# Low-rank path rebuilt in plain fp32: overlapped A transpose on VectorE, and a four-tile z reduction spread over ScalarE, VectorE and GpSimd

A Trainium2 kernel in raw Bass, reviewed for correctness before it was run.

## The reference

~~~python
import numpy as np
import jax
import jax.numpy as jnp
def _softmax(x, axis=-1):
    return jax.nn.softmax(x, axis=axis)
def _gelu(x):
    return jax.nn.gelu(x, approximate=True)
def _silu(x):
    return jax.nn.silu(x)
def _sigmoid(x):
    return jax.nn.sigmoid(x)
def _layernorm(x, axis=-1, eps=1e-05):
    m = jnp.mean(x, axis=axis, keepdims=True)
    v = jnp.var(x, axis=axis, keepdims=True)
    return (x - m) / jnp.sqrt(v + eps)
def _scatter_add(tgt, idx, src, axis=0):
    return tgt.at[idx].add(src)
def _segment_sum(src, seg, n):
    return jax.ops.segment_sum(src, seg, n)
kernel_name = 'mk_cond_resid_d2_seqx_r2_7e80f1'
def setup_inputs(seed: int=0):
    np.random.seed(seed)
    _w = jnp.asarray
    def _rec_inputs():
        import jax
        import jax.numpy as jnp
        _rk = jax.random.key(seed)
        x = -7.109e-05 + 0.9999 * jax.random.normal(jax.random.fold_in(_rk, 1), (64, 128, 2048), jnp.float32)
        _lenS = 128 - jax.random.randint(jax.random.fold_in(_rk, 7), (64,), 0, max(1, 128 // 4) + 1, jnp.int32)
        _lenS2 = 128 - jax.random.randint(jax.random.fold_in(_rk, 8), (64,), 0, max(1, 128 // 4) + 1, jnp.int32)
        itok_B_0_15 = jax.random.randint(jax.random.fold_in(_rk, 11), (64,), 0, 16, jnp.int32)
        itok_B_4_50 = jax.random.randint(jax.random.fold_in(_rk, 12), (64,), 4, 51, jnp.int32)
        return (x, itok_B_0_15, itok_B_4_50)
    x, itok_B_0_15, itok_B_4_50 = _rec_inputs()
    def _L0_cond_setup():
        import jax, jax.numpy as jnp
        import numpy as np
        NUM_CONDITIONS = 16
        IN_CH = 128
        OUT_CH = 128
        B = 64
        T = 2048
        key = jax.random.key(seed)
        k_x, k_w, k_c = jax.random.split(key, 3)
        x = jax.random.normal(k_x, (B, IN_CH, T), dtype=jnp.float32)
        bound = float(np.sqrt(6.0 / IN_CH))
        weights = jax.random.uniform(k_w, (NUM_CONDITIONS, IN_CH, OUT_CH), dtype=jnp.float32, minval=-bound, maxval=bound)
        condition = jax.random.randint(k_c, (B,), 0, NUM_CONDITIONS, dtype=jnp.int64)
        return {'x': x, 'weights': weights, 'condition': condition}
    _L0_cond_all = _L0_cond_setup()
    _L0_cond_in = {k: v for k, v in _L0_cond_all.items() if k in ('weights',)}
    del _L0_cond_all
    def _L1_cond_setup():
        import jax, jax.numpy as jnp
        import numpy as np
        RANK = 16
        ALPHA = 16.0
        SCALING = ALPHA / RANK
        key = jax.random.key(seed)
        k1, k2, k3, k4 = jax.random.split(key, 4)
        batch, n_tok, d_in, d_out, n_adapters, rank = (8, 1024, 2048, 2048, 64, RANK)
        x = jax.random.normal(k1, (batch, n_tok, d_in), dtype=jnp.float32)
        A = jax.random.normal(k2, (n_adapters, d_out, rank), dtype=jnp.float32) * 0.02
        B = jax.random.normal(k3, (n_adapters, rank, d_in), dtype=jnp.float32)
        adapter_ids = jax.random.randint(k4, (batch,), 0, n_adapters, dtype=jnp.int32)
        return {'x': x, 'A': A, 'B': B, 'adapter_ids': adapter_ids}
    _L1_cond_all = _L1_cond_setup()
    _L1_cond_in = {k: v for k, v in _L1_cond_all.items() if k in ('A', 'B')}
    del _L1_cond_all
    return {'x': x, 'itok_B_0_15': itok_B_0_15, 'itok_B_4_50': itok_B_4_50, 'L0_cond_weights': _L0_cond_in['weights'], 'L1_cond_A': _L1_cond_in['A'], 'L1_cond_B': _L1_cond_in['B']}
def reference(x, itok_B_0_15, itok_B_4_50, L0_cond_weights, L1_cond_A, L1_cond_B):
    import jax
    import jax.numpy as jnp
    def _L0_cond_ref(x, weights, condition):
        import jax, jax.numpy as jnp
        import numpy as np
        NUM_CONDITIONS = 16
        IN_CH = 128
        OUT_CH = 128
        B = 64
        T = 2048
        W = weights[condition]
        return jnp.einsum('bct,bcd->bdt', x, W)
    def _L1_cond_ref(x, A, B, adapter_ids):
        import jax, jax.numpy as jnp
        import numpy as np
        RANK = 16
        ALPHA = 16.0
        SCALING = ALPHA / RANK
        B_req = B[adapter_ids]
        A_req = A[adapter_ids]
        Bx = jnp.einsum('bni,bri->bnr', x, B_req)
        out = jnp.einsum('bnr,bor->bno', Bx, A_req)
        return out * SCALING
    x = x + _L0_cond_ref(x, L0_cond_weights, itok_B_0_15)
    x = x + _L1_cond_ref(x, L1_cond_A, L1_cond_B, itok_B_4_50)
    return x
_drawn_inputs = setup_inputs
def setup_inputs(seed=0):
    import zlib
    import numpy as np
    out = dict(_drawn_inputs(seed))
    spreads = {}
    factors = {}
    for name, (base, spread) in spreads.items():
        noise = np.random.default_rng([zlib.crc32(name.encode()), seed]).standard_normal(out[name].shape)
        drawn = base * np.exp(spread * noise) if base else spread * noise
        out[name] = jnp.asarray(drawn.astype(out[name].dtype))
    for name, factor in factors.items():
        out[name] = (out[name] * factor).astype(out[name].dtype)
    return out
~~~

## The kernel before

This version passed the check below.

~~~python
from contextlib import ExitStack
import concourse.bass as bass
from concourse import mybir
F32 = mybir.dt.float32
F32R = mybir.dt.float32r
I32 = mybir.dt.int32
ALU = mybir.AluOpType
AX = mybir.AxisListType
P = 128
BATCHES, CHANNELS, TIME = 64, 128, 2048
CONDITIONS = 16
RANK = 16
HL = 2 * RANK
TILE = 32
CHUNKS = TIME // P
UNITS = 4
IN_UNIT = CHUNKS // UNITS
UNIT = IN_UNIT * P
BLOCK = 32
QUADS = P // BLOCK
JS = UNIT // BLOCK
BANK_OF = (0, 1, 2, 0)
BODY = 4
TURNS = BATCHES // BODY
def live(count):
    return not (isinstance(count, int) and count <= 0)
def exists(k, last):
    return not (last and k >= BODY)
def begun(b):
    return not (isinstance(b, int) and b < 0)
def cond_lora_residual(nc, x, cond_ids, adapter_ids, weights, lora, out):
    with ExitStack() as ctx:
        def sbuf(name, shape, dtype=F32):
            return ctx.enter_context(nc.sbuf_tensor(name, shape, dtype))
        def psum(name):
            return ctx.enter_context(nc.psum_tensor(name, [P, UNIT], F32))
        def sem(name):
            return ctx.enter_context(nc.semaphore(name))
        ident = sbuf("ident", [P, P])
        spread = sbuf("spread", [P, P // RANK, RANK])
        w_all = sbuf("w_all", [P, CONDITIONS, P])
        ids = sbuf("ids", [1, 2, BATCHES], I32)
        w_first = [sbuf(f"w_first{k}", [P, P]) for k in range(2)]
        x_in = [sbuf(f"x_in{k}", [P, TIME]) for k in range(BODY)]
        x_out = [sbuf(f"x_out{k}", [P, TIME]) for k in range(BODY)]
        m_sel = [sbuf(f"m_sel{k}", [P, P]) for k in range(BODY)]
        ab_in = [sbuf(f"ab_in{k}", [P, (CHUNKS + JS) * RANK]) for k in range(BODY)]
        a_hl = [sbuf(f"a_hl{i}", [P, JS, HL], F32R) for i in range(2)]
        at_turn = sbuf("at_turn", [P, JS, BLOCK])
        at = [sbuf(f"at{i}", [P, JS, BLOCK], F32R) for i in range(2)]
        ft = [[sbuf(f"ft{i}{u}", [P, UNIT]) for u in range(UNITS)] for i in range(BODY)]
        z_t = sbuf("z_t", [P, P])
        g_hi = sbuf("g_hi", [P, P], F32R)
        g_lo = sbuf("g_lo", [P, P], F32R)
        f_bank = [psum(f"f_bank{i}") for i in range(max(BANK_OF) + 1)]
        low_bank = [psum(f"low_bank{u}") for u in range(UNITS)]
        zg_bank = psum("zg_bank")
        z_ps = zg_bank[:, 0:P]
        g_ps = zg_bank[:, P:2 * P]
        ids_in = sem("ids_in")
        w_in = sem("w_in")
        w_first_in = [sem(f"w_first_in{k}") for k in range(2)]
        first_loaded = [sem(f"first_loaded{u}") for u in range(UNITS)]
        x_loaded = [sem(f"x_loaded{k}") for k in range(BODY)]
        ab_loaded = [sem(f"ab_loaded{k}") for k in range(BODY)]
        stored = [sem(f"stored{k}") for k in range(BODY)]
        ident_zeroed = sem("ident_zeroed")
        ident_made = sem("ident_made")
        constants_made = sem("constants_made")
        m_picked = sem("m_picked")
        a_rounded = sem("a_rounded")
        a_split = sem("a_split")
        a_turned = sem("a_turned")
        at_made = sem("at_made")
        f_made = sem("f_made")
        copied = sem("copied")
        z_done = sem("z_done")
        z_joined = sem("z_joined")
        g_done = sem("g_done")
        g_rounded = sem("g_rounded")
        g_split = sem("g_split")
        low_done = sem("low_done")
        added = sem("added")
        def raw_a(k):
            return ab_in[k][:, CHUNKS * RANK:].rearrange("p (j r) -> p j r", r=RANK)
        block = ctx.enter_context(nc.Block())
        @block.sync
        def _(sp):
            def adapter_of(b):
                return sp.value_load(ids[0:1, 1, bass.ds(b, 1)], min_val=0, max_val=lora.shape[0] - 1)
            def load_x(k, b):
                sp.dma_start(x_in[k][:], x[b]).then_inc(x_loaded[k], 16)
            def load_ab(k, adapter):
                sp.dma_start(ab_in[k][:], lora[adapter]).then_inc(ab_loaded[k], 16)
            sp.dma_start(ids[0:1, 0, :], cond_ids).then_inc(ids_in, 16)
            sp.dma_start(ids[0:1, 1, :], adapter_ids).then_inc(ids_in, 16)
            for u in range(UNITS):
                cols = slice(UNIT * u, UNIT * (u + 1))
                sp.dma_start(x_in[0][:, cols], x[0, :, cols]).then_inc(first_loaded[u], 16)
            sp.wait_ge(ids_in, 32)
            for k in range(2):
                cond = sp.value_load(ids[0:1, 0, k:k + 1], min_val=0, max_val=CONDITIONS - 1)
                sp.dma_start(w_first[k][:], weights[cond]).then_inc(w_first_in[k], 16)
                load_ab(k, adapter_of(k))
                if k == 0:
                    load_x(1, 1)
            sp.dma_start(w_all[:], weights.rearrange("m c d -> c m d")).then_inc(w_in, 16)
            for k in range(2, BODY):
                load_x(k, k)
                load_ab(k, adapter_of(k))
            def turn(q, last):
                for k in range(BODY):
                    b = BODY * q + k
                    if not last:
                        sp.wait_ge(f_made, UNITS * (b + 1))
                        load_x(k, b + BODY)
                    if begun(b - 1) and exists(k + BODY - 1, last):
                        adapter = adapter_of(b + BODY - 1)
                        sp.wait_ge(z_done, b)
                        sp.wait_ge(a_split, b)
                        load_ab((k - 1) % BODY, adapter)
                    if begun(b - 2):
                        sp.wait_ge(added, UNITS * (b - 1))
                        sp.dma_start(out[b - 2], x_out[(k - 2) % BODY][:]).then_inc(stored[(k - 2) % BODY], 16)
            turn(0, False)
            with sp.Fori(1, TURNS - 1) as q:
                turn(q, False)
            turn(TURNS - 1, True)
            for b in (BATCHES - 2, BATCHES - 1):
                for u in range(UNITS):
                    cols = slice(UNIT * u, UNIT * (u + 1))
                    sp.wait_ge(added, UNITS * b + u + 1)
                    sp.dma_start(out[b, :, cols], x_out[b % BODY][:, cols]).then_inc(stored[b % BODY], 16)
            for k in range(BODY):
                sp.wait_ge(stored[k], 16 * (TURNS if k < BODY - 2 else TURNS - 1 + UNITS))
        @block.gpsimd
        def _(pool):
            nc.gpsimd.memset(ident[:], 0.0).then_inc(ident_zeroed, 1)
            pool.wait_ge(ident_zeroed, 1)
            nc.gpsimd.affine_select(out=ident[:], in_=ident[:], compare_op=ALU.not_equal, fill=1.0, base=0,
                                    pattern=[[-1, P]], channel_multiplier=1).then_inc(ident_made, 1)
            def pick_m(k, b):
                cond = pool.value_load(ids[0:1, 0, bass.ds(b, 1)], min_val=0, max_val=CONDITIONS - 1)
                nc.gpsimd.tensor_tensor(m_sel[k][:], w_all[:, cond, :], ident[:], ALU.add).then_inc(m_picked, 1)
            def round_a(k):
                nc.gpsimd.tensor_copy(a_hl[k % 2][:, :, 0:RANK], raw_a(k)).then_inc(a_rounded, 1)
            def rest_of_a(k, b):
                pool.wait_ge(a_rounded, b + 1)
                nc.gpsimd.tensor_tensor(a_hl[k % 2][:, :, RANK:HL], raw_a(k), a_hl[k % 2][:, :, 0:RANK],
                                        ALU.subtract).then_inc(a_split, 1)
            def place_at(k):
                nc.gpsimd.tensor_copy(at[k % 2][:], at_turn[:]).then_inc(at_made, 1)
            pool.wait_ge(ids_in, 32)
            pool.wait_ge(ident_made, 1)
            for k in range(2):
                pool.wait_ge(w_first_in[k], 16)
                nc.gpsimd.tensor_tensor(m_sel[k][:], w_first[k][:], ident[:], ALU.add).then_inc(m_picked, 1)
            pool.wait_ge(ab_loaded[0], 16)
            round_a(0)
            rest_of_a(0, 0)
            pool.wait_ge(w_in, 16)
            pick_m(2, 2)
            def turn(q, last):
                for k in range(BODY):
                    b = BODY * q + k
                    if exists(k + 3, last):
                        if live(b):
                            pool.wait_ge(f_made, UNITS * b)
                    if exists(k + 1, last):
                        if live(b):
                            pool.wait_ge(a_turned, b)
                        pool.wait_ge(ab_loaded[(k + 1) % BODY], 16 * (q + (k + 1) // BODY + 1))
                    if exists(k + 3, last):
                        pick_m((k + 3) % BODY, b + 3)
                    if exists(k + 1, last):
                        round_a((k + 1) % BODY)
                        pool.wait_ge(a_turned, b + 1)
                        if live(b - 1):
                            pool.wait_ge(low_done, b - 1)
                        rest_of_a((k + 1) % BODY, b + 1)
                        place_at(k)
                if last:
                    pool.wait_ge(a_turned, BATCHES)
                    pool.wait_ge(low_done, BATCHES - 2)
                    place_at(BODY - 1)
            turn(0, False)
            with pool.Fori(1, TURNS - 1) as q:
                turn(q, False)
            turn(TURNS - 1, True)
        @block.scalar
        def _(act):
            def copy_unit(k, u, b):
                act.wait_ge(f_made, UNITS * b + u + 1)
                nc.scalar.copy(ft[k][u][:], f_bank[BANK_OF[u]][:]).then_inc(copied, 1)
            def turn(q, last):
                for k in range(BODY):
                    b = BODY * q + k
                    if live(q):
                        act.wait_ge(added, UNITS * (b - BODY + 1))
                    for u in range(UNITS):
                        copy_unit(k, u, b)
            turn(0, False)
            with act.Fori(1, TURNS) as q:
                turn(q, False)
        @block.vector
        def _(dve):
            def add_unit(k, u):
                nc.vector.tensor_tensor(x_out[k][:, UNIT * u:UNIT * (u + 1)], low_bank[u][:], ft[k][u][:],
                                        ALU.add).then_inc(added, 1)
            def add_batch(k, b, turns):
                if live(turns):
                    dve.wait_ge(stored[k], 16 * turns)
                dve.wait_ge(low_done, b + 1)
                for u in range(UNITS):
                    add_unit(k, u)
            def turn_a(k, b):
                dve.wait_ge(a_split, b + 1)
                if live(b):
                    dve.wait_ge(at_made, b)
                nc.vector.transpose(at_turn[:], a_hl[k % 2][:].bitcast(F32)).then_inc(a_turned, 1)
            def join_z(b):
                dve.wait_ge(z_done, b + 1)
                nc.vector.tensor_copy(z_t[:], z_ps).then_inc(z_joined, 1)
            def split_g(b):
                dve.wait_ge(g_done, b + 1)
                nc.vector.tensor_copy(g_hi[:], g_ps).then_inc(g_rounded, 1)
                dve.wait_ge(g_rounded, b + 1)
                nc.vector.tensor_tensor(g_lo[:], g_ps, g_hi[:], ALU.subtract).then_inc(g_split, 1)
            nc.vector.memset(z_ps, 0.0).then_inc(constants_made, 1)
            dve.wait_ge(ident_made, 1)
            first_halves = ident[:].rearrange("k (m t r) -> k t r m", t=TILE // RANK, r=RANK)[:, 0:1]
            nc.vector.tensor_reduce(spread[:], first_halves.to_broadcast([P, P // RANK, RANK, P // TILE]),
                                    AX.X, ALU.add).then_inc(constants_made, 1)
            turn_a(0, 0)
            def turn(q, last):
                for k in range(BODY):
                    b = BODY * q + k
                    join_z(b)
                    if begun(b - 1):
                        add_batch((k - 1) % BODY, b - 1, q - (k == 0))
                    split_g(b)
                    if exists(k + 1, last):
                        turn_a(k + 1, b + 1)
                if last:
                    add_batch(BODY - 1, BATCHES - 1, TURNS - 1)
            turn(0, False)
            with dve.Fori(1, TURNS - 1) as q:
                turn(q, False)
            turn(TURNS - 1, True)
        @block.tensor
        def _(pe):
            def mix_unit(k, u, b, turns):
                k = k % BODY
                if isinstance(b, int) and b == 0:
                    pe.wait_ge(first_loaded[u], 16)
                elif u == 0:
                    pe.wait_ge(x_loaded[k], 16 * (turns - (k == 0)))
                if u == 0:
                    pe.wait_ge(m_picked, b + 1)
                left = UNITS * (b if u == UNITS - 1 else b - 1) + (1 if u == UNITS - 1 else UNITS if u == 0 else u + 1)
                if live(left):
                    pe.wait_ge(copied, left)
                for c in range(IN_UNIT):
                    last = nc.tensor.matmul(f_bank[BANK_OF[u]][:, P * c:P * (c + 1)],
                                            x_in[k][:, UNIT * u + P * c:UNIT * u + P * (c + 1)], m_sel[k][:],
                                            start=(c == 0), stop=(c == IN_UNIT - 1), skip_group_check=True)
                last.then_inc(f_made, 1)
            def sum_z(k, b, turns):
                pe.wait_ge(ab_loaded[k], 16 * turns)
                pe.wait_ge(copied, UNITS * (b + 1))
                if live(b):
                    pe.wait_ge(g_split, b)
                for u in range(UNITS):
                    for c in range(IN_UNIT):
                        first = RANK * (IN_UNIT * u + c)
                        last = nc.tensor.matmul(z_ps[TILE * c:TILE * c + RANK, :],
                                                ab_in[k][:, first:first + RANK],
                                                ft[k][u][:, P * c:P * (c + 1)],
                                                start=(u == 0), stop=(u == UNITS - 1))
                last.then_inc(z_done, 1)
            def spread_z(b):
                pe.wait_ge(z_joined, b + 1)
                nc.tensor.matmul(g_ps, spread[:].rearrange("k n r -> k (n r)"), z_t[:],
                                 start=True, stop=True).then_inc(g_done, 1)
            def add_low_rank(k, b):
                pe.wait_ge(at_made, b + 1)
                if live(b):
                    pe.wait_ge(added, UNITS * b)
                for made, part in ((g_rounded, g_hi), (g_split, g_lo)):
                    pe.wait_ge(made, b + 1)
                    for c in range(IN_UNIT):
                        for u in range(UNITS):
                            rows = slice(BLOCK * u, BLOCK * (u + 1))
                            js = slice(c * (P // BLOCK), (c + 1) * (P // BLOCK))
                            last = nc.tensor.matmul(low_bank[u][:, P * c:P * (c + 1)],
                                                    at[k % 2][rows, js, :].rearrange("m j i -> m (j i)"), part[rows, :],
                                                    start=(part is g_hi and c == 0), stop=(part is g_lo and c == IN_UNIT - 1),
                                                    skip_group_check=True)
                last.then_inc(low_done, 1)
            pe.wait_ge(ident_made, 1)
            pe.wait_ge(constants_made, 2)
            for u in range(UNITS):
                mix_unit(0, u, 0, 1)
            def turn(q, last):
                for k in range(BODY):
                    b = BODY * q + k
                    if exists(k + 1, last):
                        for u in range(UNITS):
                            mix_unit(k + 1, u, b + 1, q + (k + 1) // BODY + 1)
                    sum_z(k, b, q + 1)
                    if begun(b - 1):
                        add_low_rank((k - 1) % BODY, b - 1)
                    spread_z(b)
                if last:
                    add_low_rank(BODY - 1, BATCHES - 1)
            turn(0, False)
            with pe.Fori(1, TURNS - 1) as q:
                turn(q, False)
            turn(TURNS - 1, True)
_INS = ['x', 'itok_B_0_15', 'itok_B_4_50', 'L0_cond_weights']
def laid_out_b(b):
    n = b.shape[0]
    return b.reshape(n, RANK, CHUNKS, P).transpose(0, 3, 2, 1).reshape(n, P, CHUNKS * RANK)
def laid_out_a(a):
    n = a.shape[0]
    return a.reshape(n, UNITS, JS, BLOCK, RANK).transpose(0, 1, 3, 2, 4).reshape(n, P, JS * RANK)
def kernel(**inputs):
    import numpy as np
    import concourse.bacc as bacc
    from concourse.bass_utils import run_bass_kernel_spmd
    nc = bacc.Bacc("TRN2", target_bir_lowering=False, num_devices=1)
    given = {name: np.asarray(inputs[name]) for name in _INS}
    given["lora"] = np.concatenate([laid_out_b(np.asarray(inputs["L1_cond_B"])),
                                    laid_out_a(np.asarray(inputs["L1_cond_A"]))], axis=2)
    arrays, args = {}, []
    for name, a in given.items():
        if name.startswith("itok"):
            a = a.reshape(1, -1)
        a = np.ascontiguousarray(a)
        arrays[f"in_{name}"] = a
        args.append(nc.dram_tensor(f"in_{name}", a.shape, mybir.dt.from_np(a.dtype), kind="ExternalInput").ap())
    out = nc.dram_tensor("out", (BATCHES, P, TIME), F32, kind="ExternalOutput").ap()
    cond_lora_residual(nc, *args, out)
    result = run_bass_kernel_spmd(nc, [arrays], core_ids=[0])
    turned = result.results[0]["out"].reshape(BATCHES, P, CHUNKS, CHANNELS)
    return np.ascontiguousarray(turned.transpose(0, 3, 2, 1)).reshape(BATCHES, CHANNELS, TIME)
~~~

## The change

The low-rank half drops the float32r high/low split and the spreading matmul. VectorE transposes A straight from the loaded rows, reading overlapping 32-wide windows so that the first 16 rows of each quadrant hold A transposed. The four partial z tiles in PSUM are summed pairwise, ScalarE copying the even tiles and VectorE adding the odd ones. VectorE and GpSimd then write the total at the start of each quadrant, and TensorE runs one fp32 matmul per unit and chunk with K=16. ScalarE now copies the next batch's units before it handles z.

~~~diff
--- before.py
+++ after.py
@@ -1,25 +1,23 @@
 from contextlib import ExitStack
 import concourse.bass as bass
 from concourse import mybir
 F32 = mybir.dt.float32
-F32R = mybir.dt.float32r
 I32 = mybir.dt.int32
 ALU = mybir.AluOpType
-AX = mybir.AxisListType
 P = 128
 BATCHES, CHANNELS, TIME = 64, 128, 2048
 CONDITIONS = 16
 RANK = 16
-HL = 2 * RANK
 TILE = 32
 CHUNKS = TIME // P
 UNITS = 4
 IN_UNIT = CHUNKS // UNITS
 UNIT = IN_UNIT * P
 BLOCK = 32
 QUADS = P // BLOCK
 JS = UNIT // BLOCK
+BY_DVE, BY_POOL = (0, 1), (2, 3)
 BANK_OF = (0, 1, 2, 0)
 BODY = 4
 TURNS = BATCHES // BODY
 def live(count):
@@ -36,28 +34,23 @@
             return ctx.enter_context(nc.psum_tensor(name, [P, UNIT], F32))
         def sem(name):
             return ctx.enter_context(nc.semaphore(name))
         ident = sbuf("ident", [P, P])
-        spread = sbuf("spread", [P, P // RANK, RANK])
         w_all = sbuf("w_all", [P, CONDITIONS, P])
         ids = sbuf("ids", [1, 2, BATCHES], I32)
         w_first = [sbuf(f"w_first{k}", [P, P]) for k in range(2)]
         x_in = [sbuf(f"x_in{k}", [P, TIME]) for k in range(BODY)]
         x_out = [sbuf(f"x_out{k}", [P, TIME]) for k in range(BODY)]
         m_sel = [sbuf(f"m_sel{k}", [P, P]) for k in range(BODY)]
-        ab_in = [sbuf(f"ab_in{k}", [P, (CHUNKS + JS) * RANK]) for k in range(BODY)]
-        a_hl = [sbuf(f"a_hl{i}", [P, JS, HL], F32R) for i in range(2)]
-        at_turn = sbuf("at_turn", [P, JS, BLOCK])
-        at = [sbuf(f"at{i}", [P, JS, BLOCK], F32R) for i in range(2)]
+        ab_in = [sbuf(f"ab_in{k}", [P, (JS + CHUNKS) * RANK]) for k in range(BODY)]
+        at = [sbuf(f"at{i}", [P, JS, BLOCK]) for i in range(2)]
         ft = [[sbuf(f"ft{i}{u}", [P, UNIT]) for u in range(UNITS)] for i in range(BODY)]
-        z_t = sbuf("z_t", [P, P])
-        g_hi = sbuf("g_hi", [P, P], F32R)
-        g_lo = sbuf("g_lo", [P, P], F32R)
+        z_pair = [sbuf(f"z_pair{i}", [RANK, P]) for i in range(2)]
+        z_two = [sbuf(f"z_two{i}", [RANK, P]) for i in range(2)]
+        z_all = [sbuf(f"z_all{i}", [P, P]) for i in range(2)]
         f_bank = [psum(f"f_bank{i}") for i in range(max(BANK_OF) + 1)]
         low_bank = [psum(f"low_bank{u}") for u in range(UNITS)]
-        zg_bank = psum("zg_bank")
-        z_ps = zg_bank[:, 0:P]
-        g_ps = zg_bank[:, P:2 * P]
+        z_bank = psum("z_bank")
         ids_in = sem("ids_in")
         w_in = sem("w_in")
         w_first_in = [sem(f"w_first_in{k}") for k in range(2)]
         first_loaded = [sem(f"first_loaded{u}") for u in range(UNITS)]
@@ -65,25 +58,23 @@
         ab_loaded = [sem(f"ab_loaded{k}") for k in range(BODY)]
         stored = [sem(f"stored{k}") for k in range(BODY)]
         ident_zeroed = sem("ident_zeroed")
         ident_made = sem("ident_made")
-        constants_made = sem("constants_made")
         m_picked = sem("m_picked")
-        a_rounded = sem("a_rounded")
-        a_split = sem("a_split")
         a_turned = sem("a_turned")
-        at_made = sem("at_made")
         f_made = sem("f_made")
         copied = sem("copied")
         z_done = sem("z_done")
-        z_joined = sem("z_joined")
-        g_done = sem("g_done")
-        g_rounded = sem("g_rounded")
-        g_split = sem("g_split")
+        z_copied = sem("z_copied")
+        z_paired = sem("z_paired")
+        z_placed_dve = sem("z_placed_dve")
+        z_placed_pool = sem("z_placed_pool")
         low_done = sem("low_done")
         added = sem("added")
-        def raw_a(k):
-            return ab_in[k][:, CHUNKS * RANK:].rearrange("p (j r) -> p j r", r=RANK)
+        def rows_of_z(c):
+            return z_bank[TILE * c:TILE * c + RANK, 0:P]
+        def rows_of_unit(u):
+            return slice(BLOCK * u, BLOCK * u + RANK)
         block = ctx.enter_context(nc.Block())
         @block.sync
         def _(sp):
             def adapter_of(b):
@@ -116,9 +107,9 @@
                         load_x(k, b + BODY)
                     if begun(b - 1) and exists(k + BODY - 1, last):
                         adapter = adapter_of(b + BODY - 1)
                         sp.wait_ge(z_done, b)
-                        sp.wait_ge(a_split, b)
+                        sp.wait_ge(a_turned, b)
                         load_ab((k - 1) % BODY, adapter)
                     if begun(b - 2):
                         sp.wait_ge(added, UNITS * (b - 1))
                         sp.dma_start(out[b - 2], x_out[(k - 2) % BODY][:]).then_inc(stored[(k - 2) % BODY], 16)
@@ -141,49 +132,30 @@
                                     pattern=[[-1, P]], channel_multiplier=1).then_inc(ident_made, 1)
             def pick_m(k, b):
                 cond = pool.value_load(ids[0:1, 0, bass.ds(b, 1)], min_val=0, max_val=CONDITIONS - 1)
                 nc.gpsimd.tensor_tensor(m_sel[k][:], w_all[:, cond, :], ident[:], ALU.add).then_inc(m_picked, 1)
-            def round_a(k):
-                nc.gpsimd.tensor_copy(a_hl[k % 2][:, :, 0:RANK], raw_a(k)).then_inc(a_rounded, 1)
-            def rest_of_a(k, b):
-                pool.wait_ge(a_rounded, b + 1)
-                nc.gpsimd.tensor_tensor(a_hl[k % 2][:, :, RANK:HL], raw_a(k), a_hl[k % 2][:, :, 0:RANK],
-                                        ALU.subtract).then_inc(a_split, 1)
-            def place_at(k):
-                nc.gpsimd.tensor_copy(at[k % 2][:], at_turn[:]).then_inc(at_made, 1)
+            def place_z(k, b):
+                pool.wait_ge(z_paired, 2 * (b + 1))
+                if live(b - 1):
+                    pool.wait_ge(low_done, b - 1)
+                for u in BY_POOL:
+                    nc.gpsimd.tensor_tensor(z_all[k % 2][rows_of_unit(u), :], z_pair[0][:], z_pair[1][:],
+                                            ALU.add).then_inc(z_placed_pool, 1)
             pool.wait_ge(ids_in, 32)
             pool.wait_ge(ident_made, 1)
             for k in range(2):
                 pool.wait_ge(w_first_in[k], 16)
                 nc.gpsimd.tensor_tensor(m_sel[k][:], w_first[k][:], ident[:], ALU.add).then_inc(m_picked, 1)
-            pool.wait_ge(ab_loaded[0], 16)
-            round_a(0)
-            rest_of_a(0, 0)
             pool.wait_ge(w_in, 16)
             pick_m(2, 2)
             def turn(q, last):
                 for k in range(BODY):
                     b = BODY * q + k
                     if exists(k + 3, last):
                         if live(b):
                             pool.wait_ge(f_made, UNITS * b)
-                    if exists(k + 1, last):
-                        if live(b):
-                            pool.wait_ge(a_turned, b)
-                        pool.wait_ge(ab_loaded[(k + 1) % BODY], 16 * (q + (k + 1) // BODY + 1))
-                    if exists(k + 3, last):
                         pick_m((k + 3) % BODY, b + 3)
-                    if exists(k + 1, last):
-                        round_a((k + 1) % BODY)
-                        pool.wait_ge(a_turned, b + 1)
-                        if live(b - 1):
-                            pool.wait_ge(low_done, b - 1)
-                        rest_of_a((k + 1) % BODY, b + 1)
-                        place_at(k)
-                if last:
-                    pool.wait_ge(a_turned, BATCHES)
-                    pool.wait_ge(low_done, BATCHES - 2)
-                    place_at(BODY - 1)
+                    place_z(k, b)
             turn(0, False)
             with pool.Fori(1, TURNS - 1) as q:
                 turn(q, False)
             turn(TURNS - 1, True)
@@ -191,18 +163,29 @@
         def _(act):
             def copy_unit(k, u, b):
                 act.wait_ge(f_made, UNITS * b + u + 1)
                 nc.scalar.copy(ft[k][u][:], f_bank[BANK_OF[u]][:]).then_inc(copied, 1)
-            def turn(q, last):
-                for k in range(BODY):
-                    b = BODY * q + k
-                    if live(q):
-                        act.wait_ge(added, UNITS * (b - BODY + 1))
-                    for u in range(UNITS):
-                        copy_unit(k, u, b)
-            turn(0, False)
-            with act.Fori(1, TURNS) as q:
-                turn(q, False)
+            def copy_z(b):
+                act.wait_ge(z_done, b + 1)
+                if live(b):
+                    act.wait_ge(z_paired, 2 * b)
+                for i in range(2):
+                    nc.scalar.copy(z_two[i][:], rows_of_z(2 * i)).then_inc(z_copied, 1)
+            for u in range(UNITS):
+                copy_unit(0, u, 0)
+            def turn(q, last):
+                for k in range(BODY):
+                    b = BODY * q + k
+                    if exists(k + 1, last):
+                        if live(b - BODY + 2):
+                            act.wait_ge(added, UNITS * (b - BODY + 2))
+                        for u in range(UNITS):
+                            copy_unit((k + 1) % BODY, u, b + 1)
+                    copy_z(b)
+            turn(0, False)
+            with act.Fori(1, TURNS - 1) as q:
+                turn(q, False)
+            turn(TURNS - 1, True)
         @block.vector
         def _(dve):
             def add_unit(k, u):
                 nc.vector.tensor_tensor(x_out[k][:, UNIT * u:UNIT * (u + 1)], low_bank[u][:], ft[k][u][:],
@@ -212,36 +195,37 @@
                     dve.wait_ge(stored[k], 16 * turns)
                 dve.wait_ge(low_done, b + 1)
                 for u in range(UNITS):
                     add_unit(k, u)
-            def turn_a(k, b):
-                dve.wait_ge(a_split, b + 1)
-                if live(b):
-                    dve.wait_ge(at_made, b)
-                nc.vector.transpose(at_turn[:], a_hl[k % 2][:].bitcast(F32)).then_inc(a_turned, 1)
-            def join_z(b):
-                dve.wait_ge(z_done, b + 1)
-                nc.vector.tensor_copy(z_t[:], z_ps).then_inc(z_joined, 1)
-            def split_g(b):
-                dve.wait_ge(g_done, b + 1)
-                nc.vector.tensor_copy(g_hi[:], g_ps).then_inc(g_rounded, 1)
-                dve.wait_ge(g_rounded, b + 1)
-                nc.vector.tensor_tensor(g_lo[:], g_ps, g_hi[:], ALU.subtract).then_inc(g_split, 1)
-            nc.vector.memset(z_ps, 0.0).then_inc(constants_made, 1)
-            dve.wait_ge(ident_made, 1)
-            first_halves = ident[:].rearrange("k (m t r) -> k t r m", t=TILE // RANK, r=RANK)[:, 0:1]
-            nc.vector.tensor_reduce(spread[:], first_halves.to_broadcast([P, P // RANK, RANK, P // TILE]),
-                                    AX.X, ALU.add).then_inc(constants_made, 1)
-            turn_a(0, 0)
-            def turn(q, last):
-                for k in range(BODY):
-                    b = BODY * q + k
-                    join_z(b)
+            def turn_a(k, b, turns):
+                dve.wait_ge(ab_loaded[k], 16 * turns)
+                if live(b - 1):
+                    dve.wait_ge(low_done, b - 1)
+                flat = ab_in[k][:, 0:JS * RANK + RANK]
+                blocks = bass.AP(flat.tensor, flat.offset, [flat.ap[0], [RANK, JS], [1, BLOCK]])
+                nc.vector.transpose(at[k % 2][:], blocks).then_inc(a_turned, 1)
+            def sum_tiles(k, b):
+                for i in range(2):
+                    dve.wait_ge(z_copied, 2 * b + i + 1)
+                    if i == 0 and live(b):
+                        dve.wait_ge(z_placed_pool, len(BY_POOL) * b)
+                        dve.wait_ge(z_placed_dve, len(BY_DVE) * b)
+                    nc.vector.tensor_tensor(z_pair[i][:], rows_of_z(2 * i + 1), z_two[i][:], ALU.add).then_inc(z_paired, 1)
+                dve.wait_ge(z_paired, 2 * (b + 1))
+                if live(b - 1):
+                    dve.wait_ge(low_done, b - 1)
+                for u in BY_DVE:
+                    nc.vector.tensor_tensor(z_all[k % 2][rows_of_unit(u), :], z_pair[0][:], z_pair[1][:],
+                                            ALU.add).then_inc(z_placed_dve, 1)
+            turn_a(0, 0, 1)
+            def turn(q, last):
+                for k in range(BODY):
+                    b = BODY * q + k
+                    sum_tiles(k, b)
                     if begun(b - 1):
                         add_batch((k - 1) % BODY, b - 1, q - (k == 0))
-                    split_g(b)
                     if exists(k + 1, last):
-                        turn_a(k + 1, b + 1)
+                        turn_a((k + 1) % BODY, b + 1, q + (k + 1) // BODY + 1)
                 if last:
                     add_batch(BODY - 1, BATCHES - 1, TURNS - 1)
             turn(0, False)
             with dve.Fori(1, TURNS - 1) as q:
@@ -268,38 +252,31 @@
             def sum_z(k, b, turns):
                 pe.wait_ge(ab_loaded[k], 16 * turns)
                 pe.wait_ge(copied, UNITS * (b + 1))
                 if live(b):
-                    pe.wait_ge(g_split, b)
+                    pe.wait_ge(z_paired, 2 * b)
                 for u in range(UNITS):
                     for c in range(IN_UNIT):
-                        first = RANK * (IN_UNIT * u + c)
-                        last = nc.tensor.matmul(z_ps[TILE * c:TILE * c + RANK, :],
-                                                ab_in[k][:, first:first + RANK],
+                        first = RANK * (JS + IN_UNIT * u + c)
+                        last = nc.tensor.matmul(rows_of_z(c), ab_in[k][:, first:first + RANK],
                                                 ft[k][u][:, P * c:P * (c + 1)],
                                                 start=(u == 0), stop=(u == UNITS - 1))
                 last.then_inc(z_done, 1)
-            def spread_z(b):
-                pe.wait_ge(z_joined, b + 1)
-                nc.tensor.matmul(g_ps, spread[:].rearrange("k n r -> k (n r)"), z_t[:],
-                                 start=True, stop=True).then_inc(g_done, 1)
             def add_low_rank(k, b):
-                pe.wait_ge(at_made, b + 1)
+                pe.wait_ge(a_turned, b + 1)
+                pe.wait_ge(z_placed_dve, len(BY_DVE) * (b + 1))
+                pe.wait_ge(z_placed_pool, len(BY_POOL) * (b + 1))
                 if live(b):
                     pe.wait_ge(added, UNITS * b)
-                for made, part in ((g_rounded, g_hi), (g_split, g_lo)):
-                    pe.wait_ge(made, b + 1)
-                    for c in range(IN_UNIT):
-                        for u in range(UNITS):
-                            rows = slice(BLOCK * u, BLOCK * (u + 1))
-                            js = slice(c * (P // BLOCK), (c + 1) * (P // BLOCK))
-                            last = nc.tensor.matmul(low_bank[u][:, P * c:P * (c + 1)],
-                                                    at[k % 2][rows, js, :].rearrange("m j i -> m (j i)"), part[rows, :],
-                                                    start=(part is g_hi and c == 0), stop=(part is g_lo and c == IN_UNIT - 1),
-                                                    skip_group_check=True)
+                for c in range(IN_UNIT):
+                    for u in range(UNITS):
+                        rows = rows_of_unit(u)
+                        js = slice(c * (P // BLOCK), (c + 1) * (P // BLOCK))
+                        last = nc.tensor.matmul(low_bank[u][:, P * c:P * (c + 1)],
+                                                at[k % 2][rows, js, :].rearrange("r j i -> r (j i)"),
+                                                z_all[k % 2][rows, :], start=(c == 0), stop=(c == IN_UNIT - 1),
+                                                skip_group_check=True)
                 last.then_inc(low_done, 1)
-            pe.wait_ge(ident_made, 1)
-            pe.wait_ge(constants_made, 2)
             for u in range(UNITS):
                 mix_unit(0, u, 0, 1)
             def turn(q, last):
                 for k in range(BODY):
@@ -309,9 +286,8 @@
                             mix_unit(k + 1, u, b + 1, q + (k + 1) // BODY + 1)
                     sum_z(k, b, q + 1)
                     if begun(b - 1):
                         add_low_rank((k - 1) % BODY, b - 1)
-                    spread_z(b)
                 if last:
                     add_low_rank(BODY - 1, BATCHES - 1)
             turn(0, False)
             with pe.Fori(1, TURNS - 1) as q:
@@ -329,10 +305,10 @@
     import concourse.bacc as bacc
     from concourse.bass_utils import run_bass_kernel_spmd
     nc = bacc.Bacc("TRN2", target_bir_lowering=False, num_devices=1)
     given = {name: np.asarray(inputs[name]) for name in _INS}
-    given["lora"] = np.concatenate([laid_out_b(np.asarray(inputs["L1_cond_B"])),
-                                    laid_out_a(np.asarray(inputs["L1_cond_A"]))], axis=2)
+    given["lora"] = np.concatenate([laid_out_a(np.asarray(inputs["L1_cond_A"])),
+                                    laid_out_b(np.asarray(inputs["L1_cond_B"]))], axis=2)
     arrays, args = {}, []
     for name, a in given.items():
         if name.startswith("itok"):
             a = a.reshape(1, -1)
~~~

## The check

The check is the build for the chip, then a run in the instruction-level simulator with its race detector on. The run must end, and the outputs must be finite and agree with the reference within bounds. The ways it can end:

A. it passes
B. a data race: two accesses to the same memory (SBUF, PSUM or DRAM) that nothing orders, a PSUM bank conflict among them
C. a semaphore race: a wait that different increments can meet, or an increment or clear that is not ordered with a wait and can change what the wait sees
D. deadlock or hang: instructions wait on each other for ever, whether the build finds the cycle, the simulator stops, or the run times out
E. NaN or inf turns up in an output or on the way
F. wrong values: finite, but they differ from the reference by more than the check allows
G. a read of memory that was never written or still holds another tile's data, or an access out of bounds
H. the build refuses the kernel: no space, an operand or instruction that the hardware rules do not allow, or a check of the builder such as low-precision accumulation
I. the chip stops the program with an error

## The review, before the run

**z_bank (least trust).** `sum_z(b)` writes it after `pe.wait_ge(z_paired, 2 * b)`. That count needs both VectorE adds of batch b-1, and each add waits for its ScalarE copy, so every reader is finished. `copy_z` waits `z_done >= b+1`.

VectorE's first add waits only `z_copied >= 2b+1`. It can therefore read partitions 32–47 while ScalarE's second copy reads 64–79 of the same bank. The Trainium skill's PSUM page puts collisions at bank × 32-partition quadrant and reports different quadrants running clean. These are quadrants 1 and 2. VectorE's second add, on quadrant 3, waits for both copies. This is safe unless the detector works on whole banks.

**Partition moves.** ScalarE copies from partition 64 to 0. VectorE adds PSUM at 32 or 96 to SBUF at 0, one input from each memory. The `z_all` adds take both SBUF inputs at partition 0, so the same-quadrant input rule holds. Outputs go to 32u. GpSimd writes 64 and 96 from inputs at 0, which is the likeliest target for a builder refusal. All starts are quadrant starts with 16 rows.

**z_two, z_pair, z_all.**
- `z_two` is rewritten after `z_paired >= 2b`, when batch b-1's adds have read it.
- `z_pair` is rewritten after `z_placed_pool >= 2b` and `z_placed_dve >= 2b`, so both readers are done. The read after write on VectorE has `z_paired >= 2*(b+1)`.
- `z_all[b%2]` is rewritten after `low_done >= b-1`, so batch b-2 is consumed. PE waits on both placed semaphores at 2(b+1).
- Each of these semaphores has a single incrementing engine. Totals are 128 each for z_copied, z_paired and both placed counts.

**Transpose of A.** Windows have step 16, count 16 and width 32. The last element is 15·16+31 = 271, inside the 272-column slice and the 512-column row. It spills into loaded B data, so nothing unwritten is read. The result is `at[32u+m, j, i] = A[512u+32j+i, m]` for m < 16. Rows 16–31 are unused because `rows_of_unit` takes 16. `at[b%2]` is rewritten after `low_done >= b-1`.

**ab_in.** The host now concatenates A then B, and `first = RANK * (JS + ...)` ends at 512. VectorE waits `ab_loaded` with `q + (k+1)//BODY + 1`, the right load count. The reload waits `z_done >= b` and `a_turned >= b`, covering both readers and both waits on the semaphore.

**ft.** Batch b+1 overwrites batch b-3's slot after `added >= 4(b-2)`, which covers batches through b-3. The first reuse is b=3, with wait 4. That batch's `sum_z` precedes its `low_done`, which precedes its adds.

**low_bank.** PE waits `added >= 4b`. `start` at c=0 clears the bank's bits, and chunks 1–3 overwrite disjoint columns. Row tile u always writes bank u. K=16 at 32u in fp32 mirrors the M=16 column tiles that already worked in `sum_z`.

**Deadlock.** PE turn b runs mix(b+1), sum_z(b), low(b-1). ScalarE turn b copies b+1, then copies z(b). VectorE runs sum(b), add(b-1), turn_a(b+1). `mix(b+1)` unit 3 needs the first copy of b+1, which sits behind `copy_z(b-1)`, which needs `sum_z(b-1)`, one PE turn earlier. ScalarE's `added` wait needs VectorE turn b-2. GpSimd's pick of b+3 sits behind `place_z(b-1)` and is needed at PE turn b+2. Every edge points backwards.

**Ends of the loops.** `a_turned` reaches 64. In the last turn ScalarE skips the copies for k=3 but still does `copy_z(63)`. GpSimd places all 64 batches. `add_low_rank(63)` waits 64, 128, 128 and 252, all reachable.

**Numerics and leftovers.** Everything is fp32, and z is the sum of four tiles as the reference needs. Removed names (`HL`, `F32R`, `AX`, `constants_made`) have no remaining uses. PSUM is 3+4+1 = 8 banks. SBUF use stays near 120 KiB per partition.

Chances: A 68, B 12, C 1, D 2, E 1, F 3, G 2, H 10, I 1.

Forecast: A.

## The result

The version failed with a data race.

~~~text
RaceCondition: Serialization hazard (Pool instruction with Q7 core 4 writing SBUF partitions 64-79 then Pool instruction with Q7 core 0 writing SBUF partitions 64-79): the earlier instruction is Pool instruction #11 and engine Pool is only synchronized with Pool instructions through #9 when the current instruction issues; two Q7 cores both reading, or both writing, the same 16 SBUF partitions at the same time can corrupt data and hang the Pool engine (seen on trn2 hardware). Make the Pool engine wait for the earlier instruction's completion before it issues the current one.
Earlier instruction:
I-465 :  PL TensorTensor out=[dt.float32@m_sel3_set:[[128, 128], [1, 128]]] in=[dt.float32@w_all_set:R[Pool_tmp_470][[2048, 128], [1, 128]], dt.float32@ident_set:[[128, 128], [1, 128]]] op=AluOpType.add  update:S[m_picked]++1
Current instruction:
I-473 :  PL TensorTensor wait:S[z_paired]>=2 out=[dt.float32@z_all0_set+8192:[[128, 16], [1, 128]]] in=[dt.float32@z_pair0_set:[[128, 16], [1, 128]], dt.float32@z_pair1_set:[[128, 16], [1, 128]]] op=AluOpType.add  update:S[z_placed_pool]++1
~~~

## The repair

A later version passed the same check. Against the failing version:

~~~diff
--- before.py
+++ after.py
@@ -14,9 +14,8 @@
 IN_UNIT = CHUNKS // UNITS
 UNIT = IN_UNIT * P
 BLOCK = 32
-QUADS = P // BLOCK
 JS = UNIT // BLOCK
-BY_DVE, BY_POOL = (0, 1), (2, 3)
+BY_DVE, BY_ACT = (0, 1), (2, 3)
 BANK_OF = (0, 1, 2, 0)
 BODY = 4
 TURNS = BATCHES // BODY
@@ -67,7 +66,7 @@
         z_copied = sem("z_copied")
         z_paired = sem("z_paired")
         z_placed_dve = sem("z_placed_dve")
-        z_placed_pool = sem("z_placed_pool")
+        z_placed_act = sem("z_placed_act")
         low_done = sem("low_done")
         added = sem("added")
         def rows_of_z(c):
@@ -133,13 +132,6 @@
             def pick_m(k, b):
                 cond = pool.value_load(ids[0:1, 0, bass.ds(b, 1)], min_val=0, max_val=CONDITIONS - 1)
                 nc.gpsimd.tensor_tensor(m_sel[k][:], w_all[:, cond, :], ident[:], ALU.add).then_inc(m_picked, 1)
-            def place_z(k, b):
-                pool.wait_ge(z_paired, 2 * (b + 1))
-                if live(b - 1):
-                    pool.wait_ge(low_done, b - 1)
-                for u in BY_POOL:
-                    nc.gpsimd.tensor_tensor(z_all[k % 2][rows_of_unit(u), :], z_pair[0][:], z_pair[1][:],
-                                            ALU.add).then_inc(z_placed_pool, 1)
             pool.wait_ge(ids_in, 32)
             pool.wait_ge(ident_made, 1)
             for k in range(2):
@@ -154,7 +146,6 @@
                         if live(b):
                             pool.wait_ge(f_made, UNITS * b)
                         pick_m((k + 3) % BODY, b + 3)
-                    place_z(k, b)
             turn(0, False)
             with pool.Fori(1, TURNS - 1) as q:
                 turn(q, False)
@@ -170,6 +161,13 @@
                     act.wait_ge(z_paired, 2 * b)
                 for i in range(2):
                     nc.scalar.copy(z_two[i][:], rows_of_z(2 * i)).then_inc(z_copied, 1)
+            def place_z(k, b):
+                act.wait_ge(z_placed_dve, len(BY_DVE) * b + 1)
+                if live(b - 1):
+                    act.wait_ge(low_done, b - 1)
+                for u in BY_ACT:
+                    nc.scalar.copy(z_all[k % 2][rows_of_unit(u), :], z_all[k % 2][rows_of_unit(BY_DVE[0]), :]
+                                   ).then_inc(z_placed_act, 1)
             for u in range(UNITS):
                 copy_unit(0, u, 0)
             def turn(q, last):
@@ -181,6 +179,7 @@
                         for u in range(UNITS):
                             copy_unit((k + 1) % BODY, u, b + 1)
                     copy_z(b)
+                    place_z(k, b)
             turn(0, False)
             with act.Fori(1, TURNS - 1) as q:
                 turn(q, False)
@@ -207,7 +206,6 @@
                 for i in range(2):
                     dve.wait_ge(z_copied, 2 * b + i + 1)
                     if i == 0 and live(b):
-                        dve.wait_ge(z_placed_pool, len(BY_POOL) * b)
                         dve.wait_ge(z_placed_dve, len(BY_DVE) * b)
                     nc.vector.tensor_tensor(z_pair[i][:], rows_of_z(2 * i + 1), z_two[i][:], ALU.add).then_inc(z_paired, 1)
                 dve.wait_ge(z_paired, 2 * (b + 1))
@@ -264,7 +262,7 @@
             def add_low_rank(k, b):
                 pe.wait_ge(a_turned, b + 1)
                 pe.wait_ge(z_placed_dve, len(BY_DVE) * (b + 1))
-                pe.wait_ge(z_placed_pool, len(BY_POOL) * (b + 1))
+                pe.wait_ge(z_placed_act, len(BY_ACT) * (b + 1))
                 if live(b):
                     pe.wait_ge(added, UNITS * b)
                 for c in range(IN_UNIT):
~~~

## Which parts matter

Each of these was run through the same check:

- only the part of the repair at lines 136 to 157 (from `def place_z(k, b):`) of the failing version: deadlocked ("DeadlockException: Deadlock detected! / simulate(): machine quiescent with 44 timeline(s) still parked — deadlock: /   core 0 I-1267: parked on DeviceAcquire { device: Engine { engine: PE, component: WAIT_STAGE }, role: OTHER, parts: DeviceParts { mask: 65535, mode: 0 } }")
- the repair without its part at lines 184 to 184 (from `turn(0, False)`) of the failing version: deadlocked ("DeadlockException: Deadlock detected! / simulate(): machine quiescent with 48 timeline(s) still parked — deadlock: /   core 0 I-1256: parked on DeviceAcquire { device: Engine { engine: PE, component: WAIT_STAGE }, role: OTHER, parts: DeviceParts { mask: 65535, mode: 0 } }")

## Why

**The fault.** The Pool stream gained an instruction whose Q7 cores write partitions that other cores serve:

`nc.gpsimd.tensor_tensor(z_all[k % 2][rows_of_unit(u), :], z_pair[0][:], z_pair[1][:],`

Its inputs start at partition 0. Its output starts at `BLOCK * u`, so 64 for u=2 and 96 for u=3. The message attributes this write of partitions 64–79 to core 0. `pick_m` covers 128 partitions in place, and there the message has core 4 writing 64–79.

The two instructions can be placed. Only batch 0 gives a wait of `z_paired` >= 2·(0+1) = 2, and offset 8192 is 64·128, so I-473 is `place_z(0, 0)` with u=2. Just before it, in `turn(0, False)` with k=0, Pool issues `pick_m(3, 3)`. That is the `m_sel3` add that bumps `m_picked`, I-465.

The tensors are disjoint. The conflict is over the 16 partitions that two cores write.

**Why the wait does not help.** `place_z(0, 0)` waits only for `z_paired`, because `live(b - 1)` is false. Tracing back, `z_paired` follows `z_copied`, then `z_done`, then `sum_z(0)`. In PE order `sum_z(0)` follows the mix of batch 1, which waited `m_picked` >= 2. That proves the adds into `m_sel[0]` and `m_sel[1]`, while the add into `m_sel[3]` is the fourth. "Through #9" against #11 would fit this distance of two adds, but the tool's numbering is not shown.

By the code the gap repeats up to b=60: for b >= 1 `place_z(b)` proves `m_picked` >= b+3, through VectorE's wait on `z_placed_pool`, while the pick just ahead brings it to b+4. In the other direction, `pick_m` for b+3 waits only `f_made` >= 4b, which does not prove that `place_z(b-1)` has finished. Both of these are read from the code, not run.

**The repair.** Deleting `place_z` and its call from the Pool block removes the fault. Every remaining Pool tensor instruction spans 128 partitions with its output, and its inputs if it has any, starting at partition 0, so each core stays on its own. That is a cure, not a silenced check.

The rest re-homes the work. ScalarE copies the finished total from VectorE's first block, after `z_placed_dve` reaches 2b+1, into the quadrants at 64 and 96. PE waits on `z_placed_act` instead. VectorE's wait on `z_placed_pool` goes, because nothing but VectorE reads `z_pair` any more.

The part runs show that these lines belong together:
- With only the Pool lines removed, nothing increments `z_placed_pool`. VectorE's `sum_tiles(1)` and PE's `add_low_rank(0)`, both in the k=1 trip of `turn(0, False)`, still wait for 2. The run deadlocked with a PE instruction parked.
- Without ScalarE's call `place_z(k, b)` after `copy_z(b)`, nothing increments `z_placed_act`. `add_low_rank(0)` waits for 2, and the run deadlocked again.

Neither printed line names the semaphore; the pairing comes from the code. Removing `QUADS` has nothing to do with the fault.

**Not settled.** A smaller change would keep the work on Pool. It would wait for `m_picked` to reach b+4 (at most 64) before `place_z`, and for `z_placed_pool` before the next pick. It is not run.

## On a chip

By the tool message it can matter: two Q7 cores writing the same 16 partitions at once "can corrupt data and hang the Pool engine (seen on trn2 hardware)". The Trainium skill's GPSIMD engine page supports the premise that consecutive Pool instructions do not hold the cores back for one another, but its measured harm is a stale read, so the write-against-write harm rests on the message. No chip run of this kernel is shown, so whether the two adds really overlap in time there is not known.

## The review in hindsight

The review forecast a pass with 12 on B. It stopped on the right instruction and asked the wrong question: "GpSimd writes 64 and 96 from inputs at 0, which is the likeliest target for a builder refusal." It weighed whether the operand was legal and never asked which Q7 core performs the write or what that core's neighbours are still doing.

Its buffer checks went tensor by tensor. `z_all` was cleared against its own readers and writers, and `m_sel`, which does not overlap it, was never set against it. The order between consecutive Pool instructions was not examined.

The code shows the missing order; that it matters for disjoint tensors is the message's rule. `pick_m((k + 3) % BODY, b + 3)` is directly followed by `place_z(k, b)`. The Pool block has no wait on `m_picked`, and for `place_z(0, 0)` the strongest evidence carried back through `z_paired` is `pe.wait_ge(m_picked, b + 1)` for the mix of the next batch. With b=0 that is 2 against a needed 4.

Least trust went to the ScalarE and VectorE accesses of `z_bank` in different quadrants. The printed failure is not about those, and the repaired version keeps them and passes.

## What to carry to other kernels

When a GpSimd instruction's output starts at a different partition from its inputs, write down which Q7 core touches which 16 partitions, and do the same for the Pool instructions before and after it that no wait separates from it. Two cores both writing, or both reading, the same partitions need a wait on the earlier instruction's completion even if the tensors are disjoint, because Pool program order does not hold the cores together. Trace a wait on another engine's semaphore back to the Pool increment it really proves. When such work moves to another engine, move its increments too, and move every wait on them or drop it where what it guarded is gone: both partial repairs here deadlocked.
